# A change to a kernel

A Trainium2 kernel in raw Bass. Each change is traced through the code before it is run; then its result is given, and at the end why.

## The inputs

The reference program's inputs, by name, type and shape:

~~~text
x: float32 [128, 32, 256]
itok_B_1_198: int32 [128]
itok_Bx257_0_4111: int32 [128, 257]
itok_B_37_3939: int32 [128]
L0_cond_weights: float32 [200, 32, 32]
L1_cond_Wq: float32 [256, 256]
L1_cond_Wk: float32 [128, 256]
L1_cond_Wv: float32 [128, 256]
L1_cond_Wo: float32 [256, 256]
L1_cond_q_norm_scale: float32 [32]
L1_cond_k_norm_scale: float32 [32]
L1_cond_k_blocks: float32 [4112, 4, 16, 32]
L1_cond_v_blocks: float32 [4112, 4, 16, 32]
~~~

## The kernel

This version passes the check below. Parts that the changes do not touch are left out, as marked.

~~~python
import numpy as np
import concourse.bass as bass
from concourse import mybir
from contextlib import ExitStack
F32 = mybir.dt.float32
BF16 = mybir.dt.bfloat16
I32 = mybir.dt.int32
ALU = mybir.AluOpType
ACT = mybir.ActivationFunctionType
AX = mybir.AxisListType
P = 128
B, T, D = 128, 32, 256
H, G, HD = 8, 4, 32
H2 = H // G
HALF = HD // 2
BLOCK, WINDOW = 16, 128
# ... lines 17 to 22 left out
BW = G * BLOCK * HD
TOK = G * HD
TPS = P // T
NT = B // TPS
NG = NT // 2
NS = 2 * NT
SLOTS = 11
PADDED = 16
BACK = WINDOW // BLOCK
WR = 3
KEYS = SLOTS * BLOCK
CH = KEYS // 2
OFFS = BLOCK // 2
NW = WR * B
ORDER = (2, 0, 1)
SKIP = 65536.0
# ... lines 39 to 67 left out
        "seq_in_tile": (p[:, None] % TPS == np.arange(TPS)[None, :]),
# ... lines 69 to 77 left out
def build(nc, at, x, cond, table, kv_lens, l0_w, wq, wk, wv, wo, q_scale, k_scale, k_blocks, v_blocks, consts, out):
    with ExitStack() as ctx:
        def sb(name, cols, dt=F32):
            return ctx.enter_context(nc.sbuf_tensor(name, [P, cols], dt))
        def sem(name):
            return ctx.enter_context(nc.semaphore(name))
        l0_rows = nc.dram_tensor("l0_rows", (B, T * HD), F32, kind="Internal").ap()
        new_rows = nc.dram_tensor("new_rows", (NW * BLOCK, 2 * TOK), F32, kind="Internal").ap()
        upd = [nc.dram_tensor(n, (NW, BW), F32, kind="Internal").ap() for n in ("updated_k", "updated_v")]
        X = sb("x_res", NT * D)
        Q = sb("q_rows", NT * D)
        CST = sb("consts", consts.shape[1])
        WO_T = sb("wo_t", H2 * D)
        WQ_T = sb("wq_t", 2 * D)[:, :]
        RSTD_Q = sb("rstd_q", NT * H)
        ROWS = sb("rows", NW)[:, :]
        small = sb("small", 600)
        ints = sb("ints", 120, I32)
        ARENA = sb("arena", 31744)
        def c(name, a=0, b=None):
            s, n = at[name]
            return CST[:, s + a:s + (n if b is None else b)]
# ... lines 100 to 107 left out
        slot_no, blk = cut(SLOTS), cut(PADDED)
# ... lines 109 to 111 left out
        match, miss = cut(SLOTS), cut(SLOTS)
        ss, sd = cut(HD), cut(HD)
        row_of, row_shifted, lost, rep_row, bits = cut(WR * BLOCK), cut(WR * BLOCK), cut(WR * BLOCK), cut(WR), cut(4)
# ... lines 115 to 123 left out
        def region(s, n):
            return ARENA[:, s:s + n]
        BASE = [[region(4096 * j + 2048 * kv, BW) for kv in range(2)] for j in range(WR)]
        W_RAW = region(8192, 1536).rearrange("p (o d) -> p o d", d=D)
        TBL_I = ARENA[:, 9728:9728 + NBLK].bitcast(I32)
        TBL = region(9728 + NBLK, NBLK)
        ANG = [region(10242 + 512 * i, NT * HALF) for i in range(3)]
        R0 = 12288
        MERGE = [region(R0 + 4096 * j, BLOCK * 2 * TOK) for j in range(WR)]
        ROW = region(R0, NT * 2 * TOK).rearrange("p (j c) -> p j c", c=2 * TOK)
        A1 = R0 + 8192
        L0_W = region(A1, NT * HD).rearrange("p (j d) -> p j d", d=HD)
        W_DIAG = [region(A1 + 1024 + P * i, P) for i in range(8)]
        W_DIAG4 = [region(A1 + 1024 + 512 * i, 512).rearrange("p (j s d) -> p j s d", j=4, s=TPS) for i in range(2)]
        W_KV = region(A1 + 2048, 2 * D).rearrange("p (c n) -> p c n", c=2)
# ... lines 139 to 144 stand in the diff
        def spare(at_, n):
            return Q[:, T * HD + at_:T * HD + at_ + n]
        MATCHES = spare(0, SLOTS * NW)
        LATER = region(0, 5 * B)
        SAME_B = [ARENA[:, 640 + NW // 2 * i:640 + NW // 2 * (i + 1)].bitcast(BF16) for i in range(WR)]
        LATER_B = [ARENA[:, 1216 + NW // 2 * i:1216 + NW // 2 * (i + 1)].bitcast(BF16) for i in range(WR)]
        COVER_B = ARENA[:, 1792:1792 + WR * BLOCK // 2].bitcast(BF16)
        SAME = [region(2048 + NW * i, NW) for i in range(2)]
        SAME_W = [region(2816 + NW * i, NW) for i in range(2)]
        LHS = [sb(f"lhs{i}", P)[:, :] for i in range(2)]
        LHS_TOK = sb("lhs_tok", P)[:, :]
        KG = [region(8192, BW), region(20480, BW)]
        VG = [region(10240, BW), region(22528, BW)]
        KT = [region(12288, BW), region(4096, BW)]
        V_LAID = [region(14336, BW), region(2048, BW)]
        PR = [region(4 * KEYS * i, 4 * KEYS).rearrange("p (u k) -> p u k", k=KEYS) for i in range(2)]
        PT = [region(16384 + 1024 * i, 1024) for i in range(4)]
        QT = [region(24576 + D * i, D) for i in range(2)]
# ... lines 163 to 169 stand in the diff
        REPEAT = ARENA[:, 31072:31136].bitcast(BF16)
        NMAX = [region(31136 + 4 * i, 4) for i in range(8)]
        SUMS = [region(31168 + 4 * i, 4) for i in range(8)]
        PS = [ctx.enter_context(nc.psum_tensor(f"bank{i}", [P, 512], F32)) for i in range(8)]
        S_PS = [PS[rg] for rg in range(TPS)]
        O_PS = [PS[2 * c_ + 1][:, 2 * KEYS:2 * KEYS + 128] for c_ in range(2)]
        P_PS, Y_PS = PS[4:6], PS[7][:, 0:D]
        consts_in, ints_in, wkv_in, wq_in, wo_in, gain_in, l0_got, l0_kept, l0_first_in, l0_in = (sem(n) for n in (
# ... lines 178 to 180 left out
        dve_step = sem("dve_step")
        spread_rhs, spread_ps, diag_set, rows_ps, rows_set = (sem(n) for n in (
            "spread_rhs", "spread_ps", "diag_set", "rows_ps", "rows_set"))
        cover_set, over_ps, lhs_tok_set, row_ps, row_set = (sem(n) for n in (
            "cover_set", "over_ps", "lhs_tok_set", "row_ps", "row_set"))
        base_set, lhs_set, idx_ps, idx_set = (sem(n) for n in (
            "base_set", "lhs_set", "idx_ps", "idx_set"))
        turned, kept_w, angles, sines, cosines, gains, tables_q, tables_k = (sem(n) for n in (
            "turned", "kept_w", "angles", "sines", "cosines", "gains", "tables_q", "tables_k"))
        l0_w_set, w_diag_set, l0_done, x1_kept, x1_turned, x1t_set, kv_done, kv_kept = (sem(n) for n in (
            "l0_w_set", "w_diag_set", "l0_done", "x1_kept", "x1_turned", "x1t_set", "kv_done", "kv_kept"))
        k_squared, k_summed, k_root, k_inverted, k_scaled, rows_filled, rows_out = (sem(n) for n in (
            "k_squared", "k_summed", "k_root", "k_inverted", "k_scaled", "rows_filled", "rows_out"))
        q_done, q_kept = (sem(n) for n in ("q_done", "q_kept"))
        base_in = [sem(f"base_in{j}") for j in range(WR)]
        rows_back = [[sem(f"{kv}_back{j}") for j in range(WR)] for kv in "kv"]
        laid = sem("laid")
        upd_k_stored, upd_v_stored = ([sem(f"upd_{kv}_stored{j}") for j in range(WR)] for kv in "kv")
        q_squared, q_summed, q_root, q_rstd = (sem(n) for n in ("q_squared", "q_summed", "q_root", "q_rstd"))
        k_in = [sem(f"k_in{i}") for i in range(2)]
        v_in = [sem(f"v_in{i}") for i in range(2)]
        kt_set, v_laid, q_scaled, qt_set, lower_set, mask_set, repeat_set = (sem(n) for n in (
            "kt_set", "v_laid", "q_scaled", "qt_set", "lower_set", "mask_set", "repeat_set"))
        scored, lowest, probs, p_turned, p_kept = (sem(n) for n in (
            "scored", "lowest", "probs", "p_turned", "p_kept"))
        v_spread = [[sem(f"v_spread{i}{b2}") for b2 in range(2)] for i in range(2)]
        inverted, summed_o, divided, at_set, y_done, y_set = (sem(n) for n in (
            "inverted", "summed_o", "divided", "at_set", "y_done", "y_set"))
# ... lines 209 to 217 stand in the diff
                     qk_gain[:, g0 + g:g0 + g + HALF].unsqueeze(1).to_broadcast([P, NT, HALF]))
                    for tab, half, trig, g in ((cos_tab, 0, cos, 0), (cos_tab, 1, cos, HALF),
                                               (sin_tab, 0, sin, HD + HALF), (sin_tab, 1, sin, 0))]
        def keys_of_chunk(n):
            a, b = KEY_CHUNKS[n]
            return ROW[:, a:b, 0:TOK]
        def chunk_flat(buf, n):
            a, b = KEY_CHUNKS[n]
            return buf[:, 0:(b - a) * TOK].rearrange("p (j c) -> p j c", c=TOK)
        def chunk_of(buf, n):
            a, b = KEY_CHUNKS[n]
            return buf[:, 0:(b - a) * TOK].rearrange("p (j g d) -> p j g d", g=G, d=HD)
# ... lines 230 to 236 left out
        def _(sp):
# ... lines 238 to 243 left out
            sp.dma_start(qk_gain[:, 0:HD], q_scale.rearrange("(o d) -> o d", o=1).to_broadcast([P, HD])).then_inc(gain_in, 16)
            sp.dma_start(qk_gain[:, 2 * HD:3 * HD], k_scale.rearrange("(o d) -> o d", o=1).to_broadcast([P, HD])).then_inc(gain_in, 16)
            sp.wait_ge(l0_got, 16)
            sp.dma_start(l0_rows, Q[:, 0:T * HD]).then_inc(l0_kept, 16)
# ... lines 248 to 261 left out
            sp.wait_ge(rows_out, 16 * NT)
            for j in ORDER:
                sp.dma_start(*read_back(j, 0)).then_inc(rows_back[0][j], 16)
# ... lines 265 to 268 left out
            def spread(g, p):
                sp.wait_ge(v_laid, 2 * g + 2)
                if not isinstance(g, int) or g >= 2:
                    sp.wait_ge(summed_o, 4 * g - 4)
                for b2 in range(2):
                    for rg in range(TPS):
                        first = T * rg + PADDED * b2
                        to = 1024 * b2 + 2 * P * rg
                        sp.dma_start(VR[p][0:CH, to:to + 2 * P], V_LAID[p][first:first + SLOTS, :]).then_inc(v_spread[p][b2], 16)
            def store(n, b2):
                sp.wait_ge(y_set, n + 1)
                sp.dma_start(out_tiles[bass.ds(n, 1)].rearrange("o p t -> p (o t)"), Y[b2]).then_inc(y_sent[b2], 16)
# ... lines 281 to 290 left out
            for b2 in range(2):
                sp.wait_ge(y_sent[b2], 16 * NG)
        @block.gpsimd
        def _(pool):
# ... lines 295 to 300 left out
            def add_eye(n):
                if n == 1:
                    pool.wait_ge(l0_in, 16)
                pool.tensor_tensor(L0_W[:, 8 * n:8 * n + 8, :], L0_W[:, 8 * n:8 * n + 8, :],
                                   c("eye_t").unsqueeze(1).to_broadcast([P, 8, HD]), ALU.add).then_inc(l0_w_set, 1)
                pool.wait_ge(l0_w_set, n + 1)
            def w_diag(q):
                if q >= 2:
                    pool.wait_ge(l0_done, 4 * (q - 1))
                wide = [P, 4, TPS, HD]
                pool.tensor_tensor(W_DIAG4[q % 2], L0_W[:, 4 * q:4 * q + 4, :].unsqueeze(2).to_broadcast(wide),
                                   c("same_quadrant").rearrange("p (s d) -> p s d", s=TPS).unsqueeze(1).to_broadcast(wide),
                                   ALU.mult).then_inc(w_diag_set, 1)
            def get_base(j):
                for kv, cache in enumerate((k_blocks, v_blocks)):
# ... lines 316 to 344 stand in the diff
                                        bounds_check=CACHE - 1, oob_is_err=False).then_inc(got[g % 2], 16)
            keys, values = (KG, k_in, k_blocks, upd[0]), (VG, v_in, v_blocks, upd[1])
            def gather_new(g, buf, got, new):
                pool.wait_ge(got[g % 2], 32 * (g // 2) + 16)
                pool.indirect_dma_start(buf[g % 2], None, new,
                                        bass.IndirectOffsetOnAxis(idx_upd[:, g:g + 1], 0),
                                        bounds_check=NW - 1, oob_is_err=False).then_inc(got[g % 2], 16)
            def scale_q(n):
                pool.tensor_tensor(QS[n % 2].rearrange("p (h d) -> p h d", d=HD),
                                   q3[:, n, :].rearrange("p (h d) -> p h d", d=HD),
                                   RSTD_Q[:, H * n:H * (n + 1)].unsqueeze(2).to_broadcast([P, H, HD]),
                                   ALU.mult).then_inc(q_scaled, 1)
            def mask(n):
# ... lines 358 to 361 left out
                pool.tensor_scalar(LOWER, c("neg_dist"), lo[:, n:n + 1], 0.0, ALU.add, ALU.max).then_inc(lower_set, 1)
                pool.tensor_scalar(UPPER, c("dist"), hi[:, n:n + 1], 0.0, ALU.subtract, ALU.max).then_inc(lower_set, 1)
                pool.wait_ge(lower_set, 2 * n + 2)
                pool.tensor_tensor(MASK[n % 2], UPPER, LOWER, ALU.add).then_inc(mask_set, 1)
            pool.wait_ge(q_rstd, 1)
# ... lines 367 to 371 left out
            pool.wait_ge(upd_k_stored[ORDER[0]], 16)
# ... lines 373 to 376 left out
            pool.wait_ge(upd_v_stored[ORDER[0]], 16)
            gather_cache(0, *values[:3])
            gather_cache(1, *keys[:3])
            gather_cache(1, *values[:3])
            for j in range(WR):
                pool.wait_ge(upd_v_stored[j], 16)
            gather_new(0, VG, v_in, upd[1])
            gather_new(1, KG, k_in, upd[0])
            gather_new(1, VG, v_in, upd[1])
            for n in range(NT - 2):
                g = n // 2 + 2
# ... lines 388 to 402 stand in the diff
            def link(ins):
                steps[0] += 1
                ins.then_inc(dve_step, 1)
                dve.wait_ge(dve_step, steps[0])
            dve.wait_ge(ints_in, 32)
            link(dve.tensor_scalar(a_i, kv_i, 4, None, ALU.arith_shift_right))
            dve.tensor_copy(kv_f, kv_i).then_inc(dve_step, 1)
            dve.tensor_copy(TBL, TBL_I).then_inc(dve_step, 1)
            steps[0] += 2
            link(dve.tensor_copy(a_f, a_i))
            dve.wait_ge(consts_in, 16)
            dve.tensor_scalar(by_tile[:, 0:NT], c("in_tile"), kv_f, None, ALU.mult).then_inc(spread_rhs, 1)
            dve.tensor_scalar(by_tile[:, NT:2 * NT], c("in_tile"), a_f, None, ALU.mult).then_inc(spread_rhs, 1)
# ... lines 416 to 419 left out
            for s in range(SLOTS):
                dve.scalar_tensor_tensor(MATCHES[:, NBLK * s:NBLK * (s + 1)], c("column"), slot_no[:, s:s + 1], TBL,
                                         ALU.is_equal, ALU.mult, accum_out=blk[:, s:s + 1]).then_inc(dve_step, 1)
            steps[0] += SLOTS
            dve.wait_ge(dve_step, steps[0])
            for j in range(WR):
                dve.tensor_scalar(DIAG[:, B * j:B * (j + 1)], c("ident"), blk[:, BACK + j:BACK + j + 1], None,
                                  ALU.mult).then_inc(diag_set, 1)
            dve.tensor_copy(base_idx, blk[:, BACK:BACK + WR]).then_inc(base_set, 1)
# ... lines 429 to 444 left out
            for k in range(4):
                dve.tensor_scalar(bits_i[:, k:k + 1], kv_i, k, 1, ALU.arith_shift_right, ALU.bitwise_and).then_inc(dve_step, 1)
            later = LATER.rearrange("p (n b) -> p n b", b=B)
            b_row = c("b_row").unsqueeze(1)
            dve.tensor_scalar(later[:, 0:2, :], b_row.to_broadcast([P, 2, B]), c("p"), None, ALU.is_le).then_inc(dve_step, 1)
            dve.tensor_scalar(later[:, 2:5, :], b_row.to_broadcast([P, 3, B]), c("p"), None, ALU.is_lt).then_inc(dve_step, 1)
            steps[0] += 6
            dve.tensor_scalar(COVER_B[:, 0:BLOCK], c("off"), r_f, None, ALU.is_ge).then_inc(cover_set, 1)
            dve.memset(COVER_B[:, BLOCK:2 * BLOCK], 1.0).then_inc(cover_set, 1)
            dve.tensor_scalar(COVER_B[:, 2 * BLOCK:], c("off"), r_f, None, ALU.is_lt).then_inc(cover_set, 1)
            dve.wait_ge(dve_step, steps[0])
            dve.tensor_copy(bits, bits_i).then_inc(dve_step, 1)
            steps[0] += 1
            dve.wait_ge(rows_set, 1)
            for j in range(WR):
                own = blk[:, BACK + j:BACK + j + 1]
                dve.tensor_scalar(SAME_B[j], ROWS, own, None, ALU.is_equal).then_inc(cover_set, 1)
                dve.scalar_tensor_tensor(LATER_B[j], ROWS, own, LATER[:, B * (WR - 1 - j):B * (2 * WR - 1 - j)],
                                         ALU.is_equal, ALU.mult).then_inc(cover_set, 1)
            dve.wait_ge(cover_set, 3 + 2 * WR)
            for j in range(WR):
                dve.tensor_tensor_reduce(out=SAME_W[j % 2], in0=SAME_B[j], in1=c("writer"), scale=1.0, scalar=0.0,
                                         op0=ALU.mult, op1=ALU.max, accum_out=match[:, BACK + j:BACK + j + 1]).then_inc(dve_step, 1)
                steps[0] += 1
                dve.wait_ge(dve_step, steps[0])
            link(dve.tensor_scalar(rep_row, match[:, BACK:], -1.0, float(BLOCK), ALU.add, ALU.mult))
            dve.wait_ge(gain_in, 32)
            link(dve.tensor_scalar(qk_gain[:, 0:HD], qk_gain[:, 0:HD], 1.0, -SCALE, ALU.add, ALU.mult))
            link(dve.tensor_scalar(qk_gain[:, HD:2 * HD], qk_gain[:, 0:HD], -1.0, None, ALU.mult))
            link(dve.tensor_scalar(qk_gain[:, 2 * HD:3 * HD], qk_gain[:, 2 * HD:3 * HD], 1.0, None, ALU.add))
            dve.tensor_scalar(qk_gain[:, 3 * HD:4 * HD], qk_gain[:, 2 * HD:3 * HD], -1.0, None, ALU.mult).then_inc(gains, 1)
            dve.wait_ge(sines, 2)
            link(dve.tensor_tensor(a2, a2, a2, ALU.mult))
            dve.tensor_scalar(a2, a2, -2.0, 1.0, ALU.mult, ALU.add).then_inc(cosines, 1)
            dve.wait_ge(cosines, 1)
            for part in table_parts(COS_K, SIN_K, 2 * HD):
# ... lines 481 to 515 stand in the diff
                ta, tb = chunk_of(TA, n), chunk_of(TB, n)
                roots = slice(G * a, G * b)
                dve.wait_ge(kv_kept, b)
                dve.tensor_tensor(ta, k4, COS_K[:, a:b, :].unsqueeze(2).to_broadcast([P, b - a, G, HD]),
                                  ALU.mult).then_inc(dve_step, 1)
                for half in range(2):
                    dve.tensor_tensor(tb[:, :, :, HALF * half:HALF * (half + 1)],
                                      k4[:, :, :, HALF * (1 - half):HALF * (2 - half)],
                                      SIN_K[:, a:b, HALF * half:HALF * (half + 1)].unsqueeze(2)
                                      .to_broadcast([P, b - a, G, HALF]), ALU.mult).then_inc(dve_step, 1)
                steps[0] += 3
                dve.wait_ge(k_squared, n + 1)
                dve.tensor_reduce(SS_K[:, roots], SQ[:, 0:(b - a) * TOK].rearrange("p (h d) -> p h d", d=HD), AX.X,
                                  ALU.add).then_inc(k_summed, 1)
                dve.wait_ge(dve_step, steps[0])
                dve.tensor_tensor(ta, ta, tb, ALU.add).then_inc(dve_step, 1)
                steps[0] += 1
                dve.wait_ge(k_root, n + 1)
                dve.reciprocal(SD_K[:, roots], SD_K[:, roots]).then_inc(k_inverted, 1)
                dve.wait_ge(k_inverted, n + 1)
                dve.wait_ge(dve_step, steps[0])
# ... lines 537 to 545 stand in the diff
            dve.tensor_copy(idx_cache, PS[6][:, 0:NG]).then_inc(idx_set, 1)
            dve.tensor_copy(idx_upd, PS[6][:, NG:2 * NG]).then_inc(idx_set, 1)
            def turn_q(n, b2):
                dve.wait_ge(q_scaled, n + 1)
# ... lines 550 to 572 stand in the diff
                dve.wait_ge(base_in[j], 32)
                dve.wait_ge(rows_back[kv][j], 16)
                covered = PS[7][:, BLOCK * j:BLOCK * (j + 1)].bitcast(I32).unsqueeze(1).unsqueeze(3).to_broadcast(wide)
                dve.copy_predicated(BASE[j][kv].rearrange("p (g o d) -> p g o d", g=G, o=BLOCK), covered,
                                    MERGE[j].rearrange("p (o c) -> p o c", o=BLOCK)[:, :, TOK * kv:TOK * (kv + 1)]
                                    .rearrange("p o (g d) -> p g o d", g=G)).then_inc(laid, 1)
            for n in range(Q_FIRST):
                rotate_q(n)
            for i in range(WR):
                lay_back(i)
# ... lines 583 to 590 stand in the diff
            def turn(buf, turned, got, done, g, p, half):
                dve.wait_ge(got[p], 16 * (g - p) + 32)
# ... lines 593 to 598 stand in the diff
                for r in range(2):
                    ins = dve.tensor_reduce(NMAX[m][:, 2 * r:2 * r + 2],
                                            S_PS[2 * c_ + r][:, 0:2 * KEYS].rearrange("p (y k) -> p y k", k=KEYS), AX.X, ALU.min)
                ins.then_inc(lowest, 1)
            def invert(j, m):
                dve.wait_ge(probs, j + 1)
                dve.reciprocal(SUMS[m], SUMS[m]).then_inc(inverted, 1)
            def divide(j, m):
                dve.wait_ge(inverted, j + 1)
                dve.wait_ge(summed_o, j + 1)
                c_, n2 = m % 2, m // 2 % 2
                to = ON[n2].rearrange("p (y r d) -> p y r d", y=2, d=HD)[:, :, 2 * c_:2 * c_ + 2, :]
                by = SUMS[m].rearrange("p (r y) -> p y r", y=2).unsqueeze(3).to_broadcast([P, 2, 2, HD])
                dve.tensor_tensor(to, O_PS[c_].rearrange("p (y r d) -> p y r d", y=2, d=HD), by, ALU.mult).then_inc(divided, 1)
            def turn_o(n, b2):
                dve.wait_ge(divided, 2 * n + 2)
                dve.transpose(AT[b2].rearrange("p (u t) -> p u t", t=T),
                              ON[b2].rearrange("p (u d) -> p u d", d=HD)).then_inc(at_set, 1)
            def add_res(n, b2, sent):
                dve.wait_ge(y_done, n + 1)
                if sent is not None:
                    dve.wait_ge(y_sent[b2], sent)
                dve.tensor_tensor(Y[b2], Y_PS, X[:, bass.ds(D * n, D)], ALU.add).then_inc(y_set, 1)
            def stage(n, m, i):
                b2, p, loop = m % 2, m // 2 % 2, not isinstance(n, int)
                new, more = loop or n < NT, loop or n + 2 < NT
                g = 2 * i + p
                for c_ in range(2):
                    j, m8 = 2 * n + c_, (2 * m + c_) % 8
                    if more and c_ == 0:
                        turn(KG, KT, k_in, kt_set, g + 1, 1 - p, b2)
                    if loop or 2 <= j < NS + 2:
                        invert(j - 2, (m8 - 2) % 8)
                    if new:
                        lowest_of(j, m8)
                    if loop or 4 <= j < NS + 4:
                        divide(j - 4, (m8 - 4) % 8)
                    if c_ == 0 and (loop or n + 1 < NT):
                        turn_q(n + 1, 1 - b2)
                    if c_ == 1 and (loop or 2 <= n < NT + 2):
                        turn_o(n - 2, b2)
# ... lines 640 to 649 stand in the diff
            for n in range(NT - 4, NT + 3):
                stage(n, n % 4, n // 4)
        @block.scalar
        def _(act):
            act.wait_ge(rows_ps, 1)
            act.activation(ROWS, PS[7][:, 0:NW], ACT.Copy).then_inc(rows_set, 1)
            for half in range(2):
                act.wait_ge(turned, half + 1)
                act.activation(W_KV[:, half, :], PS[half][:, 0:D], ACT.Copy).then_inc(kept_w, 1)
            act.wait_ge(angles, 1)
            act.activation(ANG[1], ANG[0], ACT.Sin).then_inc(sines, 1)
            act.activation(ANG[2], ANG[0], ACT.Sin, scale=0.5).then_inc(sines, 1)
            def keep_x1(j):
                act.wait_ge(l0_done, j + 1)
                act.activation(x3[:, j, :], PS[j % 2][:, 0:D], ACT.Copy).then_inc(x1_kept, 1)
            def keep_x1t(j):
                act.wait_ge(x1_turned, j + 1)
                act.activation(XT[j], PS[2 + j % 2][:, 0:D], ACT.Copy).then_inc(x1t_set, 1)
            def keep_kv(j):
                act.wait_ge(kv_done, j + 1)
                act.activation(ROW[:, j, :], PS[4 + j % 2][:, 0:D], ACT.Copy).then_inc(kv_kept, 1)
            def square_keys(n):
                if n:
                    act.wait_ge(k_summed, n)
                act.wait_ge(kv_kept, KEY_CHUNKS[n][1])
                act.activation(chunk_flat(SQ, n), keys_of_chunk(n), ACT.Square).then_inc(k_squared, 1)
            def root_keys(n):
                roots = slice(G * KEY_CHUNKS[n][0], G * KEY_CHUNKS[n][1])
                act.wait_ge(k_summed, n + 1)
                act.activation(SD_K[:, roots], SS_K[:, roots], ACT.Sqrt, bias=c("eps"), scale=1.0 / HD).then_inc(k_root, 1)
            keep_x1(0)
            for j in range(NT):
                if j == 2:
                    fill = new_rows.rearrange("(n r) c -> n (r c)", r=BLOCK // 2)
                    act.dma_start(fill, k_blocks.rearrange("n g o d -> n (g o d)")[0:fill.shape[0], :]).then_inc(rows_filled, 16)
                keep_x1t(j)
                if j + 1 < NT:
# ... lines 687 to 693 stand in the diff
                for n, (square_at, root_at) in enumerate(KEY_STEPS):
                    if j == square_at:
                        square_keys(n)
                    if j == root_at:
                        root_keys(n)
            keep_kv(NT - 1)
            root_keys(KC - 2)
            square_keys(KC - 1)
            def keep_q(j):
# ... lines 703 to 729 stand in the diff
            def exps(j, m):
                c_ = m % 2
                act.wait_ge(lowest, j + 1)
                for r in range(2):
                    if r == 1 and (not isinstance(j, int) or j >= 4):
                        act.wait_ge(divided, j - 3)
                    for y in range(2):
                        u = 2 * r + y
                        ins = act.activation(PR[c_][:, u, :], S_PS[2 * c_ + r][:, KEYS * y:KEYS * (y + 1)], ACT.Exp,
                                             bias=NMAX[m][:, u:u + 1], scale=-1.0, accum_out=SUMS[m][:, u:u + 1])
                ins.then_inc(probs, 1)
            def keep_p(j, m):
                act.wait_ge(p_turned, j + 1)
# ... lines 743 to 764 stand in the diff
                stage(j, j, j // 4)
            with act.Fori(1, NT // 4 - 1) as i:
                for m in range(8):
                    stage(8 * i + m, m, 2 * i + m // 4)
            for j in range(NS - 8, NS + 1):
                stage(j, j % 8, j // 4)
        @block.tensor
        def _(pe):
# ... lines 773 to 775 left out
            pe.matmul(PS[6][:, 0:2 * NT], c("token_of_seq"), by_tile, start=True, stop=True).then_inc(spread_ps, 1)
            pe.wait_ge(diag_set, WR)
            pe.matmul(PS[7][:, 0:NW], c("ones"), DIAG[:, 0:NW], start=True, stop=True).then_inc(rows_ps, 1)
# ... lines 779 to 783 left out
            def layer0(j):
# ... lines 785 to 788 left out
                pe.matmul(PS[j % 2][:, 0:D], W_DIAG[j % 8], x3[:, j, :], start=True, stop=True).then_inc(l0_done, 1)
# ... lines 790 to 809 left out
            def count_writers():
                pe.wait_ge(cover_set, 3 + 2 * WR)
# ... lines 812 to 817 left out
                ins.then_inc(over_ps, 1)
            def spread_rows():
                pe.wait_ge(lhs_tok_set, 1)
                pe.matmul(PS[6][:, 128:128 + NT], LHS_TOK, c("in_tile"), start=True, stop=True).then_inc(row_ps, 1)
            def spread_pages():
                pe.wait_ge(lhs_set, 1)
                pe.wait_ge(row_set, 1)
                for i in range(2):
                    ins = pe.matmul(PS[6][:, NG * i:NG * (i + 1)], LHS[i], c("in_group"), start=True, stop=True)
                ins.then_inc(idx_ps, 1)
            pe.wait_ge(kept_w, 2)
            layer0(0)
            for j in range(NT):
                pe.wait_ge(x1_kept, j + 1)
                for half in range(2):
                    ins = pe.transpose(PS[2 + j % 2][:, P * half:P * (half + 1)], x3[:, j, P * half:P * (half + 1)], ident)
                ins.then_inc(x1_turned, 1)
                if j + 1 < NT:
# ... lines 836 to 846 stand in the diff
            for j in range(NT):
                if j < 4:
                    pe.wait_ge(kv_kept, NT)
                else:
                    pe.wait_ge(q_kept, j - 3)
                for half in range(2):
                    ins = pe.matmul(PS[2 + j % 4][:, 0:D], XT[j][:, P * half:P * (half + 1)],
                                    WQ_T[:, D * half:D * (half + 1)], start=(half == 0), stop=(half == 1))
                ins.then_inc(q_done, 1)
            def keys_of(buf, g, b2):
                return buf[:, 512 * g:512 * (g + 1)].rearrange("p (c k) -> p c k", c=2)[:, :, P * b2:P * b2 + CH]
            def score(j, m):
                c_, n2, p = m % 2, m // 2 % 2, m // 4 % 2
# ... lines 860 to 876 left out
            def turn_p(j, m):
                for u in range(4):
                    for ch in range(2):
                        for x in range(2):
                            at_ = 64 * (2 * u + ch)
# ... lines 882 to 885 left out
            def attend(m):
                c_, n2, p = m % 2, m // 2 % 2, m // 4 % 2
                for r in range(2):
                    for y in range(2):
                        for ch in range(2):
                            for x in range(2):
                                at_ = 512 * x + 64 * (2 * (2 * r + y) + ch)
# ... lines 893 to 905 left out
            def stage(j, m, n, i):
                loop = not isinstance(j, int)
# ... lines 908 to 911 left out
                if loop or 4 <= j < NS + 4:
                    pe.wait_ge(p_kept, j - 3)
                    if m % 2 == 0:
                        pe.wait_ge(v_spread[1 - m // 4][m // 2 % 2], 64 * (i + m // 4))
# ... lines 916 to 954 left out
~~~

## The check

Each version is built for the chip and then run in the instruction-level simulator with its race detector on. The run must end, and the outputs must be finite and agree with the reference within bounds. A version can fail by a data race, a semaphore race, a deadlock, NaN or inf, wrong values, a read of memory that it has not written, or a refusal by the build. The simulator fills memory that was never written with NaN and refuses most reads of bytes that still belong to an earlier tile.

## Change 1, to the kernel above

~~~diff
--- before.py
+++ after.py
@@ -139,6 +139,7 @@
         XT = [Q[:, D * j:D * (j + 1)] for j in range(NT)]
         SQ, TA, TB = (region(24576 + 1024 * i, 1024) for i in range(3))
         DIAG = SQ[:, 0:512]
+        TA_LATE, TB_LATE = region(28672, 512), region(29696, 512)
         TABS = [region(27648 + 1024 * i, NT * HD).rearrange("p (j d) -> p j d", d=HD) for i in range(4)]
         COS_Q, SIN_Q, COS_K, SIN_K = TABS
         SS_K, SD_K = RSTD_Q[:, 0:NT * G], RSTD_Q[:, NT * G:2 * NT * G]
@@ -163,7 +164,7 @@
         VR = [region(6144, BW), region(25088, BW)]
         ON = [region(27136 + D * i, D) for i in range(2)]
         AT = [region(27648 + D * i, D) for i in range(2)]
-        Y = [region(28160 + D * i, D) for i in range(2)]
+        Y = [region(1408 + D * i, D) for i in range(2)]
         QS = [region(30208 + D * i, D) for i in range(2)]
         MASK = [ARENA[:, 30720 + 88 * i:30720 + 88 * (i + 1)].bitcast(BF16) for i in range(2)]
         LOWER, UPPER = region(30896, KEYS), region(31200, KEYS)
@@ -209,9 +210,14 @@
         y_sent = [sem(f"y_sent{i}") for i in range(2)]
         KEY_CHUNKS = ((0, 8), (8, 16), (16, 24), (24, 28), (28, NT))
         KC = len(KEY_CHUNKS)
-        KEY_STEPS = ((9, 18), (19, 25), (26, 30), (31, None))
-        QC, QN = 8, NT // 8
-        Q_FIRST = 5
+        KEY_STEPS = ((9, 12), (17, 24), (25, 28), (29, None))
+        Q_PARTS = tuple((j, j + 4) for j in range(0, 24, 4)) + tuple((j, j + 2) for j in range(24, NT, 2))
+        Q_FIRST, Q_AHEAD, QC = 4, 6, len(Q_PARTS)
+        def q_part(j):
+            return next(n for n, (a, b) in enumerate(Q_PARTS) if a <= j < b)
+        def q_buffers(n):
+            a, b = Q_PARTS[n]
+            return [buf[:, 0:D * (b - a)] for buf in ((SQ, TA, TB) if n < Q_AHEAD else (WQ_T, TA_LATE, TB_LATE))]
         def table_parts(cos_tab, sin_tab, g0):
             sin, cos = (a.rearrange("p (j f) -> p j f", f=HALF) for a in (ANG[1], ANG[2]))
             return [(tab[:, :, HALF * half:HALF * (half + 1)], trig,
@@ -316,29 +322,33 @@
                     pool.indirect_dma_start(BASE[j][kv], None, cache.rearrange("n g o d -> n (g o d)"),
                                             bass.IndirectOffsetOnAxis(base_idx[:, j:j + 1], 0),
                                             bounds_check=CACHE - 1, oob_is_err=False).then_inc(base_in[j], 16)
-            def put_rows(n):
-                pool.wait_ge(k_scaled, n + 1)
-                for j in range(*KEY_CHUNKS[n]):
+            def put_rows(a, b):
+                for j in range(a, b):
+                    for n in range(KC):
+                        if j == KEY_CHUNKS[n][0]:
+                            pool.wait_ge(k_scaled, n + 1)
                     pool.indirect_dma_start(new_rows, bass.IndirectOffsetOnAxis(row_idx[:, j:j + 1], 0), ROW[:, j, :], None,
                                             bounds_check=NW * BLOCK - 1, oob_is_err=False).then_inc(rows_out, 16)
             for q in range(8):
                 if q % 2 == 0:
                     add_eye(q // 2)
                 w_diag(q)
-                if q == 5:
-                    pool.wait_ge(lhs_set, 1)
+                if q == 4:
+                    pool.wait_ge(base_set, 1)
                     pool.wait_ge(kept_w, 4)
                     pool.wait_ge(tables_k, 4)
                     pool.wait_ge(tables_q, 4)
-                    pool.wait_ge(lhs_tok_set, 1)
                     get_base(ORDER[0])
+                    get_base(1)
+                if q == 5:
+                    pool.wait_ge(row_set, 1)
+                    pool.wait_ge(rows_filled, 16)
+                    put_rows(0, 3)
                 if q == 6:
-                    get_base(ORDER[1])
-                    get_base(ORDER[2])
-            pool.wait_ge(row_set, 1)
-            pool.wait_ge(rows_filled, 16)
-            for n in range(KC):
-                put_rows(n)
+                    put_rows(3, 7)
+            pool.wait_ge(lhs_set, 1)
+            get_base(0)
+            put_rows(7, NT)
             def gather_cache(g, buf, got, cache):
                 pool.indirect_dma_start(buf[g % 2], None, cache.rearrange("n g o d -> n (g o d)"),
                                         bass.IndirectOffsetOnAxis(idx_cache[:, g:g + 1], 0),
@@ -388,15 +398,16 @@
                 if n % 2 == 0 and g < NG:
                     pool.wait_ge(kt_set, n + 2)
                     gather_cache(g, *keys[:3])
-                    pool.wait_ge(v_laid, n + 2)
-                    gather_cache(g, *values[:3])
                 if n % 2 == 1 and g < NG:
                     gather_new(g, KG, k_in, upd[0])
                     gather_new(g, VG, v_in, upd[1])
                 pool.wait_ge(qt_set, n + 1)
-                pool.wait_ge(q_rstd, (n + 2) // QN + 1)
+                pool.wait_ge(q_rstd, q_part(n + 2) + 1)
                 scale_q(n + 2)
                 mask(n + 2)
+                if n % 2 == 0 and g < NG:
+                    pool.wait_ge(v_laid, n + 2)
+                    gather_cache(g, *values[:3])
         @block.vector
         def _(dve):
             steps = [0]
@@ -481,35 +492,6 @@
                 dve.tensor_tensor(*part, ALU.mult).then_inc(tables_k, 1)
             for part in table_parts(COS_Q, SIN_Q, 0):
                 dve.tensor_tensor(*part, ALU.mult).then_inc(tables_q, 1)
-            for s in range(BACK):
-                same = SAME[s % 2]
-                link(dve.tensor_scalar(same, ROWS, blk[:, s:s + 1], None, ALU.is_equal))
-                dve.tensor_tensor_reduce(out=SAME_W[s % 2], in0=same, in1=c("writer"), scale=1.0, scalar=0.0,
-                                         op0=ALU.mult, op1=ALU.max, accum_out=match[:, s:s + 1]).then_inc(dve_step, 1)
-                steps[0] += 1
-            dve.wait_ge(dve_step, steps[0])
-            link(dve.tensor_scalar(miss, match, 0.0, SKIP, ALU.is_gt, ALU.mult))
-            link(dve.tensor_tensor(blk[:, 0:SLOTS], blk[:, 0:SLOTS], miss, ALU.add))
-            lhs = [a.rearrange("p (s k) -> p s k", k=PADDED) for a in LHS]
-            place = c("seq_of_slot").unsqueeze(2).to_broadcast([P, 8, PADDED])
-            link(dve.tensor_tensor(lhs[0], blk.unsqueeze(1).to_broadcast([P, 8, PADDED]), place, ALU.mult))
-            link(dve.tensor_scalar(miss, match, 0.0, SKIP, ALU.is_equal, ALU.mult))
-            link(dve.scalar_tensor_tensor(blk[:, 0:SLOTS], match, -1.0, miss, ALU.add, ALU.add))
-            dve.tensor_tensor(lhs[1], blk.unsqueeze(1).to_broadcast([P, 8, PADDED]), place, ALU.mult).then_inc(lhs_set, 1)
-            per_off = [P, WR, BLOCK]
-            dve.wait_ge(over_ps, 1)
-            dve.tensor_tensor(row_of.rearrange("p (j o) -> p j o", o=BLOCK), c("off").unsqueeze(1).to_broadcast(per_off),
-                              rep_row.unsqueeze(2).to_broadcast(per_off), ALU.add).then_inc(dve_step, 1)
-            steps[0] += 1
-            link(dve.tensor_scalar(lost, PS[6][:, 64:64 + WR * BLOCK], 0.0, SKIP, ALU.is_gt, ALU.mult))
-            link(dve.tensor_tensor(row_of, row_of, lost, ALU.add))
-            for by, wide, bit, at_, to in ((8, 39, 3, row_of, row_shifted), (4, 35, 2, row_shifted, row_of),
-                                           (2, 33, 1, row_of, row_shifted), (1, T, 0, row_shifted, row_of)):
-                link(dve.tensor_tensor(lost[:, 0:wide], at_[:, by:by + wide], at_[:, 0:wide], ALU.subtract))
-                link(dve.scalar_tensor_tensor(to[:, 0:wide], lost[:, 0:wide], bits[:, bit:bit + 1], at_[:, 0:wide],
-                                              ALU.mult, ALU.add))
-            dve.tensor_tensor(LHS_TOK.rearrange("p (s t) -> p s t", t=T), row_of[:, 0:T].unsqueeze(1).to_broadcast([P, TPS, T]),
-                              c("seq_in_tile").unsqueeze(2).to_broadcast([P, TPS, T]), ALU.mult).then_inc(lhs_tok_set, 1)
             def rope_keys(n):
                 a, b = KEY_CHUNKS[n]
                 k4 = keys_of_chunk(n).rearrange("p j (g d) -> p j g d", d=HD)
@@ -537,9 +519,40 @@
                 dve.tensor_tensor(k4, ta, SD_K[:, roots].rearrange("p (j g) -> p j g", g=G)
                                   .unsqueeze(3).to_broadcast([P, b - a, G, HD]), ALU.mult).then_inc(k_scaled, 1)
                 dve.wait_ge(k_scaled, n + 1)
+            dve.wait_ge(tables_k, 4)
+            dve.wait_ge(tables_q, 4)
             rope_keys(0)
+            per_off = [P, WR, BLOCK]
+            dve.wait_ge(over_ps, 1)
+            dve.tensor_tensor(row_of.rearrange("p (j o) -> p j o", o=BLOCK), c("off").unsqueeze(1).to_broadcast(per_off),
+                              rep_row.unsqueeze(2).to_broadcast(per_off), ALU.add).then_inc(dve_step, 1)
+            steps[0] += 1
+            link(dve.tensor_scalar(lost, PS[6][:, 64:64 + WR * BLOCK], 0.0, SKIP, ALU.is_gt, ALU.mult))
+            link(dve.tensor_tensor(row_of, row_of, lost, ALU.add))
+            for by, wide, bit, at_, to in ((8, 39, 3, row_of, row_shifted), (4, 35, 2, row_shifted, row_of),
+                                           (2, 33, 1, row_of, row_shifted), (1, T, 0, row_shifted, row_of)):
+                link(dve.tensor_tensor(lost[:, 0:wide], at_[:, by:by + wide], at_[:, 0:wide], ALU.subtract))
+                link(dve.scalar_tensor_tensor(to[:, 0:wide], lost[:, 0:wide], bits[:, bit:bit + 1], at_[:, 0:wide],
+                                              ALU.mult, ALU.add))
+            dve.tensor_tensor(LHS_TOK.rearrange("p (s t) -> p s t", t=T), row_of[:, 0:T].unsqueeze(1).to_broadcast([P, TPS, T]),
+                              c("seq_in_tile").unsqueeze(2).to_broadcast([P, TPS, T]), ALU.mult).then_inc(lhs_tok_set, 1)
             dve.wait_ge(row_ps, 1)
             dve.tensor_copy(row_idx, PS[6][:, 128:128 + NT]).then_inc(row_set, 1)
+            for s in range(BACK):
+                same = SAME[s % 2]
+                link(dve.tensor_scalar(same, ROWS, blk[:, s:s + 1], None, ALU.is_equal))
+                dve.tensor_tensor_reduce(out=SAME_W[s % 2], in0=same, in1=c("writer"), scale=1.0, scalar=0.0,
+                                         op0=ALU.mult, op1=ALU.max, accum_out=match[:, s:s + 1]).then_inc(dve_step, 1)
+                steps[0] += 1
+            dve.wait_ge(dve_step, steps[0])
+            link(dve.tensor_scalar(miss, match, 0.0, SKIP, ALU.is_gt, ALU.mult))
+            link(dve.tensor_tensor(blk[:, 0:SLOTS], blk[:, 0:SLOTS], miss, ALU.add))
+            lhs = [a.rearrange("p (s k) -> p s k", k=PADDED) for a in LHS]
+            place = c("seq_of_slot").unsqueeze(2).to_broadcast([P, 8, PADDED])
+            link(dve.tensor_tensor(lhs[0], blk.unsqueeze(1).to_broadcast([P, 8, PADDED]), place, ALU.mult))
+            link(dve.tensor_scalar(miss, match, 0.0, SKIP, ALU.is_equal, ALU.mult))
+            link(dve.scalar_tensor_tensor(blk[:, 0:SLOTS], match, -1.0, miss, ALU.add, ALU.add))
+            dve.tensor_tensor(lhs[1], blk.unsqueeze(1).to_broadcast([P, 8, PADDED]), place, ALU.mult).then_inc(lhs_set, 1)
             for n in range(1, KC):
                 rope_keys(n)
             dve.wait_ge(idx_ps, 1)
@@ -550,23 +563,25 @@
                 dve.transpose(QT[b2].rearrange("p (h t) -> p h t", t=T),
                               QS[b2].rearrange("p (h d) -> p h d", d=HD)).then_inc(qt_set, 1)
             def rotate_q(n):
-                tiles = slice(QN * n, QN * (n + 1))
+                a, b = Q_PARTS[n]
+                tiles, j = slice(a, b), b - a
+                sq, ta, tb = q_buffers(n)
                 qt = q3[:, tiles, :].rearrange("p j (h d) -> p j h d", d=HD)
-                ta, tb = (a.rearrange("p (j h d) -> p j h d", j=QN, h=H) for a in (TA, TB))
-                wide = [P, QN, H, HD]
+                ta, tb = (buf.rearrange("p (j h d) -> p j h d", j=j, h=H) for buf in (ta, tb))
+                wide = [P, j, H, HD]
                 dve.wait_ge(q_squared, n + 1)
-                dve.tensor_reduce(ss, SQ.rearrange("p (h d) -> p h d", d=HD), AX.X, ALU.add).then_inc(q_summed, 1)
+                dve.tensor_reduce(ss[:, 0:H * j], sq.rearrange("p (h d) -> p h d", d=HD), AX.X, ALU.add).then_inc(q_summed, 1)
                 dve.tensor_tensor(ta, qt, COS_Q[:, tiles, :].unsqueeze(2).to_broadcast(wide), ALU.mult).then_inc(dve_step, 1)
                 for half in range(2):
                     dve.tensor_tensor(tb[:, :, :, HALF * half:HALF * (half + 1)],
                                       qt[:, :, :, HALF * (1 - half):HALF * (2 - half)],
-                                      SIN_Q[:, tiles, HALF * half:HALF * (half + 1)].unsqueeze(2).to_broadcast([P, QN, H, HALF]),
+                                      SIN_Q[:, tiles, HALF * half:HALF * (half + 1)].unsqueeze(2).to_broadcast([P, j, H, HALF]),
                                       ALU.mult).then_inc(dve_step, 1)
                 steps[0] += 3
                 dve.wait_ge(dve_step, steps[0])
                 link(dve.tensor_tensor(qt, ta, tb, ALU.add))
                 dve.wait_ge(q_root, n + 1)
-                dve.reciprocal(RSTD_Q[:, QN * H * n:QN * H * (n + 1)], sd).then_inc(q_rstd, 1)
+                dve.reciprocal(RSTD_Q[:, H * a:H * b], sd[:, 0:H * j]).then_inc(q_rstd, 1)
             def lay_back(i):
                 kv, j = LAYS[i]
                 wide = [P, G, BLOCK, HD]
@@ -583,8 +598,7 @@
             rotate_q(Q_FIRST)
             for i in range(WR, 2 * WR):
                 lay_back(i)
-            for n in range(Q_FIRST + 1, QC):
-                rotate_q(n)
+            rotate_q(Q_FIRST + 1)
             dve.tensor_copy(REPEAT.rearrange("p (r t) -> p r t", t=T),
                             c("eye_t").unsqueeze(1).to_broadcast([P, P // T, T])).then_inc(repeat_set, 1)
             turn_q(0, 0)
@@ -593,6 +607,13 @@
                 cols = slice(BW // 2 * half, BW // 2 * (half + 1))
                 dve.transpose(turned[p][:, cols].rearrange("p (g k o) -> p g o k", g=G, o=OFFS),
                               buf[p][:, cols].rearrange("p (g o d) -> p g o d", g=G, d=HD)).then_inc(done, 1)
+            def lay_v(g, p, half):
+                dve.wait_ge(v_in[p], 16 * (g - p) + 32)
+                if not isinstance(g, int) or g >= 2:
+                    for b2 in range(2):
+                        dve.wait_ge(v_spread[p][b2], 32 * (g - p))
+                dve.tensor_copy(V_LAID[p].rearrange("p (o c g d) -> p c o g d", o=OFFS, c=2, d=HD)[:, half, :, :, :],
+                               VG[p].rearrange("p (g o d) -> p o g d", g=G, d=HD)[:, OFFS * half:OFFS * (half + 1), :, :]).then_inc(v_laid, 1)
             def lowest_of(j, m):
                 c_ = m % 2
                 dve.wait_ge(scored, j + 1)
@@ -640,10 +661,15 @@
                     if c_ == 1 and (loop or 3 <= n):
                         sent = 16 * (g - 2 if b2 == 0 else g - 1)
                         add_res(n - 3, 1 - b2, sent if loop or n >= 5 else None)
+                    if not loop and 1 <= n <= 2:
+                        lay_v(n - 1, n - 1, c_)
+                    elif b2 == 1 and (loop or n + 1 < NT):
+                        lay_v(g + 1, 1 - p, c_)
             for half in range(2):
                 turn(KG, KT, k_in, kt_set, 0, 0, half)
             for n in range(4):
                 stage(n, n, 0)
+                rotate_q(Q_AHEAD + n)
             with dve.Fori(1, NT // 4 - 1) as i:
                 for m in range(4):
                     stage(4 * i + m, m, i)
@@ -687,7 +713,7 @@
                     keep_x1(j + 1)
                 if j:
                     keep_kv(j - 1)
-                if j == 8:
+                if j == 6:
                     for o in range(2):
                         act.wait_ge(turned, 3 + o)
                         act.activation(*((WO_T[:, :], PS[7][:, :]), (WQ_T, PS[6][:, :]))[o], ACT.Copy).then_inc(kept_w, 1)
@@ -703,27 +729,31 @@
                 act.wait_ge(q_done, j + 1)
                 act.activation(Q[:, D * j:D * (j + 1)], PS[2 + j % 4][:, 0:D], ACT.Copy).then_inc(q_kept, 1)
             def root_q(n):
+                a, b = Q_PARTS[n]
                 act.wait_ge(q_summed, n + 1)
-                act.activation(sd, ss, ACT.Sqrt, bias=c("eps"), scale=1.0 / HD).then_inc(q_root, 1)
+                act.activation(sd[:, 0:H * (b - a)], ss[:, 0:H * (b - a)], ACT.Sqrt, bias=c("eps"), scale=1.0 / HD).then_inc(q_root, 1)
             def square_q(n):
-                act.wait_ge(q_kept, QN * n + QN)
-                act.activation(SQ, Q[:, QN * D * n:QN * D * (n + 1)], ACT.Square).then_inc(q_squared, 1)
-            for j in range(QN):
-                keep_q(j)
-            root_keys(KC - 1)
-            square_q(0)
-            for n in range(1, QC):
-                for j in range(QN * n, QN * (n + 1)):
+                a, b = Q_PARTS[n]
+                act.wait_ge(q_kept, b)
+                if n:
+                    act.wait_ge(q_summed, n)
+                act.activation(q_buffers(n)[0], Q[:, D * a:D * b], ACT.Square).then_inc(q_squared, 1)
+            for n in range(Q_AHEAD):
+                for j in range(*Q_PARTS[n]):
                     keep_q(j)
-                root_q(n - 1)
-                if n >= 2:
-                    act.wait_ge(q_rstd, n - 1)
-                square_q(n)
-                if n == Q_FIRST:
-                    act.wait_ge(rows_out, 16 * NT)
+                if n == 0:
+                    root_keys(KC - 1)
+                else:
+                    root_q(n - 1)
+                if n == Q_FIRST + 1:
+                    act.wait_ge(rows_back[0][ORDER[1]], 16)
                     for j in ORDER:
                         act.dma_start(*read_back(j, 1)).then_inc(rows_back[1][j], 16)
-            root_q(QC - 1)
+                square_q(n)
+            for j in range(Q_PARTS[Q_AHEAD][0], NT):
+                keep_q(j)
+            root_q(Q_AHEAD - 1)
+            square_q(Q_AHEAD)
             for i, j in enumerate(ORDER):
                 act.wait_ge(laid, WR + i + 1)
                 act.dma_start(upd[1][P * j:P * (j + 1), :], BASE[j][1]).then_inc(upd_v_stored[j], 16)
@@ -743,22 +773,15 @@
                 for x in range(2):
                     ins = act.activation(PT[m % 4][0:CH, 512 * x:512 * (x + 1)], P_PS[x][0:CH, :], ACT.Copy)
                 ins.then_inc(p_kept, 1)
-            def lay_v(g, p, half):
-                act.wait_ge(v_in[p], 16 * (g - p) + 32)
-                if not isinstance(g, int) or g >= 2:
-                    for b2 in range(2):
-                        act.wait_ge(v_spread[p][b2], 32 * (g - p))
-                act.activation(V_LAID[p].rearrange("p (o c g d) -> p c o g d", o=OFFS, c=2, d=HD)[:, half, :, :, :],
-                               VG[p].rearrange("p (g o d) -> p o g d", g=G, d=HD)[:, OFFS * half:OFFS * (half + 1), :, :],
-                               ACT.Copy).then_inc(v_laid, 1)
             def stage(j, m, g):
                 loop = not isinstance(j, int)
                 if loop or j < NS:
                     exps(j, m)
-                    if not loop and g == 0 and m < 2:
-                        lay_v(0, 0, m)
-                    if m % 4 >= 2 and (loop or g + 1 < NG):
-                        lay_v(g + 1, 1 - m // 4, m % 2)
+                if not loop and j % 2 == 1 and j // 2 + Q_AHEAD < QC:
+                    n = j // 2 + Q_AHEAD
+                    root_q(n)
+                    if n + 1 < QC:
+                        square_q(n + 1)
                 if loop or 1 <= j:
                     keep_p(j - 1, (m - 1) % 8)
             for j in range(8):
@@ -836,11 +859,11 @@
                     layer0(j + 1)
                 if j:
                     project_kv(j - 1)
-                if j == 7:
+                if j == 5:
                     other_weights()
-                if j == 11:
+                if j == 8:
                     count_writers()
-                if j == 16:
+                if j == 15:
                     spread_rows()
             project_kv(NT - 1)
             spread_pages()
~~~

### Trace

1. Hunks in order.
- TA_LATE is ARENA 28672..29184 and TB_LATE is 29696..30208.
- Y moves to 1408..1920.
- KEY_STEPS changes. Q_PARTS has six 4-tile parts (tiles 0..23) and four 2-tile parts (24..31), so QC = 10. `q_buffers` gives parts 6..9 WQ_T and the late buffers.
- Pool: `put_rows(a, b)`, base gathers 2 and 1 at q == 4, gather 0 after `lhs_set`, rows sent at q == 5 and q == 6. The value cache gather moves behind `scale_q` and `mask`.
- DVE: the page-match block moves behind `rope_keys(0)` and `row_set`. `rotate_q` takes variable parts. `lay_v` arrives from ACT. Parts 6..9 rotate inside stages 0..3.
- ACT: weights kept at j == 6, new q loop, `root_q`/`square_q` in odd stages, `lay_v` gone.
- PE: other_weights at 5, count_writers at 8, spread_rows at 15.

2. Late buffers. NT = 32, so COS_Q is 27648..28672, SIN_Q 28672..29696, COS_K 29696..30720. TA_LATE lies on SIN_Q of tiles 0..15. Is that still needed? Part 6 starts at tile 24, whose sines start at 28672 + 768 = 29440, past 29184. Parts 0..3, which read the overlapped half, precede it on DVE, each with `dve.wait_ge(dve_step, steps[0])` after its products. TB_LATE lies on dead COS_K and ends where QS starts. AT (27648..28160) covers cosines of tiles 0..15 only. Cosines of tiles 24..31 are 28416..28672, which the old Y overlapped in address; Y has moved.

3. Y at 1408..1920. PR ends at 2 * 704 = 1408 and V_LAID[1] starts at 2048. Earlier owners are BASE[0][0], LATER_B and COVER_B. PE finished with the bf16 masks at `over_ps`. BASE[0][0] is read by the store of updated keys. The first Y write follows `y_done`, hence scores on gathered keys and values. The printed Pool waits cover all `upd_v_stored`; most of the key-store waits are left out. PR already occupies the same base tile in the same phase, and its writer stands behind the same key chain.

4. WQ_T as square buffer: 512 columns, and parts 6..9 need 2 * 256 = 512. Could PE still read weights? `square_q(6)` comes after `keep_q(31)` on ACT, which waits `q_done` 32. Closed. `ss[:, 0:H * j]` is at most 32 columns, the size of ss.

5. ss, sd and SQ reuse. `square_q(0)` follows `root_keys(4)`, which waits `k_summed` 5, so SQ is free. Later squares wait `q_summed` n. Without the old `q_rstd` wait, can `root_q(n)` overwrite sd too soon? It waits `q_summed` n+1, incremented by a DVE reduce queued behind reciprocal(n-1); the Trainium skill describes VectorE's queue as strict FIFO ("TensorE: Matmul & The Clock Gate"). The reduce writes ss only after DVE waited `q_root` n. Closed both ways.

6. Key schedule on ACT. Squares at 9, 17, 25, 29 need `kv_kept` 8, 16, 24, 28; `keep_kv(j-1)` has issued 9, 17, 25, 29. Roots at 12, 24, 28 wait `k_summed` 1, 2, 3. For 2, DVE must pass `over_ps` (PE trip 8) and `row_ps` (PE trip 15), both before ACT trip 24. No cycle.

7. PE at 5, 8, 15. other_weights overwrites PS[6] and PS[7]; its waits are left out. PE has already waited on `x1_kept`, and ACT issues `keep_x1(0)` only after reading PS[7] for ROWS and after `act.wait_ge(angles, 1)`. count_writers at 8: `x1_kept` 9 comes from ACT trip 7, after the trip-6 copies out of PS[6] and PS[7]. spread_rows waits `lhs_tok_set`, which follows DVE's read of PS[6][:, 64:112]. spread_pages waits `row_set`. No bank is shared in time on these lines.

8. Does Pool stall the diagonals? At q == 4 `w_diag(4)` (tiles 16..19) is issued first; `kept_w` 4 needs ACT trip 6. At q == 5 `w_diag(5)` is out before `row_set`, which needs PE trip 15 and so layer0(16), covered by q = 4. DVE's `rope_keys(0)` needs `k_root` 1 at ACT trip 12, earlier. After q == 7, `lhs_set` depends on DVE alone. `put_rows(0,3)` waits `k_scaled` 1; rows 3..7 ride on it; row 8 waits 2, and so on. Closed.

9. Base gathers without `lhs_set`. BASE[2] (8192..12288) covers W_RAW, TBL and ANG; `kept_w` 4, `base_set` and both table counts order those. BASE[1] (4096..8192) has no earlier printed user. SAME and SAME_W (2048..3584) are in BASE[0][1], and `get_base(0)` does wait `lhs_set`, which also follows `over_ps` for the bf16 masks. `base_idx` is copied before blk is altered.

10. Moved DVE block. The removed stretch contained waits; `rope_keys` now has explicit table waits. `rep_row`, bits and match were awaited earlier. The SAME pair alternates, and each link waits for the reduction before it. Step counts match: one per link, three in each rotate.

11. ACT's readback waits `rows_back[0][0]` instead of `rows_out`. SP issues that DMA after `sp.wait_ge(rows_out, 16 * NT)`, so the landed readback implies all rows are out. `root_q(4)` comes before this wait, so rotate_q(4), standing before lay_back 3..5, can finish. `rotate_q(5)` gets its square after the DMA issue and its root after `keep_q(31)`. ACT's upd_v stores wait `laid` 4..6, which DVE produces before rotate_q(5). No cycle.

12. Late rotations. ACT stages 1, 3, 5, 7 do roots 6, 7, 8, 9; squares 7, 8, 9 follow the first three. After DVE stage 0 (`scored` 2), rotate_q(6) increments `q_summed` 7 and waits `q_root` 7; ACT gets there after exps(1), needing `lowest` 2 from that same stage. For part 7, stage 1 and exps(3) pair likewise. `keep_p(0)` is delayed until after root_q(6), which waits on nothing later. The last block starts at j = 56, so no root repeats. Pool asks for `q_rstd` 7 only at tile 24.

13. `lay_v` on DVE. Trip n=1 lays g=0, n=2 g=1, n=3 g=2, n=5 g=3, n=29 g=15; n=31 is barred. Each g adds two to `v_laid`. Thresholds: n=3 gives g=2, p=0, `v_in` 64 and `v_spread` 64; in the loop p=0 gives g+1=2i+1, `v_spread` 64i. Correct. The copy has three free dims, fp32 SBUF to SBUF, with distinct source and destination, legal on VectorE.

14. Pool against DVE. Pool n=0 waits `v_laid` 2 from DVE stage 1, and stage 1 needs `q_scaled` 3: `scale_q(2)` is now issued before that wait. Stage 2 needs `q_scaled` 4 and K group 2 from Pool n=1, after stage 1 only. Stage 3 needs `q_scaled` 5, issued in Pool n=2 before its `v_laid` 4, and `gather_new(2)` values from Pool n=1. Pool n=4 waits `v_laid` 6 from stage 3, while stage 5 uses Pool n=3's group 3. The pattern repeats. Could the `v_spread` wait block DVE through SP's hidden order? Laying g at stage 2g-1 needs spread(g-2), which attention already needs by stage 2g-2 for its divide. Closed.

15. Weighing. No fault follows from the printed lines. The riskiest new access is TA_LATE over SIN_Q, closed by `Q_PARTS` starting the late parts at tile 24. The riskiest wait is DVE's `lay_v` against Pool, closed by moving the `v_laid` wait behind `scale_q(n + 2)`. Residual doubt sits in the left-out waits of other_weights, mask and SP's loop. The forecast is a pass.

Verdict before the run: it passes the check (chance of passing: 86 in 100).

### Result

The version passed the check. It also gave the right result on a Trainium2 chip.

## Why change 1 passed

A near version failed with a data race:

~~~text
RaceCondition: Single-core race (core 0)
READ(arena) without proper synchronization with prior op WRITE(arena) which is DVE instruction #68, but this READ is only synchronized with DVE instructions through #67.
Prior Instruction I-993 : DVE TensorTensor wait:S[cosines]>=1 out=[dt.float32@arena_set+29696:[[31744, 128], [32, 32], [1, 16]]] in=[dt.float32@arena_set+11266:[[31744, 128], [1, 512]], dt.float32@small_set+254:[[600, 128], [0, 32], [1, 16]]] op=AluOpType.mult  update:S[tables_k]++1
[cut]
~~~

From that version to this one:

~~~diff
--- before.py
+++ after.py
@@ -399,6 +399,4 @@
                     pool.wait_ge(kt_set, n + 2)
                     gather_cache(g, *keys[:3])
-                    pool.wait_ge(v_laid, n + 2)
-                    gather_cache(g, *values[:3])
                 if n % 2 == 1 and g < NG:
                     gather_new(g, KG, k_in, upd[0])
@@ -408,4 +406,7 @@
                 scale_q(n + 2)
                 mask(n + 2)
+                if n % 2 == 0 and g < NG:
+                    pool.wait_ge(v_laid, n + 2)
+                    gather_cache(g, *values[:3])
         @block.vector
         def _(dve):
@@ -519,4 +520,6 @@
                                   .unsqueeze(3).to_broadcast([P, b - a, G, HD]), ALU.mult).then_inc(k_scaled, 1)
                 dve.wait_ge(k_scaled, n + 1)
+            dve.wait_ge(tables_k, 4)
+            dve.wait_ge(tables_q, 4)
             rope_keys(0)
             per_off = [P, WR, BLOCK]
~~~

The easiest place to break was the start of `rope_keys(0)`, now directly behind the table products. Its first product reads `COS_K`. Its wait, `dve.wait_ge(kv_kept, b)`, covers only ACT's copies. The added `dve.wait_ge(tables_k, 4)` orders all four writes of `COS_K` and `SIN_K`, and `tables_q` does the same for the Q tables.

The near version lacks both waits. Its message names DVE #68, a write at arena 29696, the base of `COS_K`, with `update:S[tables_k]++1`. The reader is synchronized only through #67, likely the `tensor_scalar` counted by `cosines`. The message does not print the reader, which is likely the `ta` product. In the kernel before the change the page-match block stood between, and its `link` waits counted DVE instructions issued after the tables.

The rule comes from the message: DVE program order alone does not order a read after a write. On the chip, the Trainium skill's VectorE page measured that one intervening DVE op removes the stale read. Four Q-table products intervene, so harm there is unlikely (not run).

The other hunk closes a separate cycle (not run): Pool would wait for `v_laid` 2 before `scale_q(2)`, while DVE stage 1 needs `q_scaled` 3 in `turn_q(2, 0)` before it lays either half.

The trace in hindsight. The forecast was right. Step 10 decided the near version's risk with "rope_keys now has explicit table waits", and noted that the removed stretch contained waits, but named neither the read left unordered nor the `link` waits that had covered it. Step 14 traced the Pool cycle and closed it correctly.

Step 14 is false in one clause: attention "already needs by stage 2g-2" all of spread(g-2). Tile 2g-4 is divided there; tile 2g-3, `b2` = 1, has j = 4g-6 and 4g-5, divided in stage 2g-1. The first of those divides still precedes `lay_v`, so the closure stands.

Steps 3, 7 and 14 leaned on left-out waits for the key stores, `other_weights` and SP's loop. The result settles these for the simulator, and the separate chip run gave the right result.

To carry over. When a block of DVE work is moved out from between a producer and a consumer on DVE, list the semaphore waits that leave with it, and check that the consumer still waits on a count that covers the producer's writes.
